# A change to a kernel

A Trainium2 kernel in Tile for eight cores. Each change is traced through the code before it is run; then its result is given, and at the end why.

## The inputs

From the reference program:

~~~python
kernel_name = 'mk_seq_preln_d1_jaxref_r4_ec1551'
~~~

The reference program's inputs, by name, type and shape, before any split over the cores:

~~~text
L0_attn_x: bfloat16 [2, 4096, 256]
L0_attn_time_mix_k: bfloat16 [256]
L0_attn_time_mix_v: bfloat16 [256]
L0_attn_time_mix_r: bfloat16 [256]
L0_attn_W_k: bfloat16 [256, 256]
L0_attn_W_v: bfloat16 [256, 256]
L0_attn_W_r: bfloat16 [256, 256]
L0_attn_W_o: bfloat16 [256, 256]
L0_attn_time_decay: bfloat16 [256]
L0_attn_time_first: bfloat16 [256]
L0_ffn_w1_w: bfloat16 [1024, 256]
L0_ffn_w1_s: bfloat16 [1024]
L0_ffn_w2_w: bfloat16 [1024, 256]
L0_ffn_w2_s: bfloat16 [1024]
L0_ffn_h1_w: bfloat16 [1024, 1024]
L0_ffn_h1_s: bfloat16 [1024]
L0_ffn_h2_w: bfloat16 [1024, 1024]
L0_ffn_h2_s: bfloat16 [1024]
L0_ffn_w3_w: bfloat16 [256, 1024]
L0_ffn_w3_s: bfloat16 [256]
~~~

## The kernel

This version passes the check below.

~~~python
import numpy as np
import ml_dtypes
import concourse.bass as bass
from concourse import mybir
F32 = mybir.dt.float32
BF16 = mybir.dt.bfloat16
ACT = mybir.ActivationFunctionType
ALU = mybir.AluOpType
AX = mybir.AxisListType
CH = 256
NCH = 4
STARTS = [0, 1024]
GROUPS = [(0, 256), (256, 1024)]
NEG = -1.0e30
EM30 = float(np.exp(-30.0))
LN_EPS = 1e-5
PFX = "L0_attn_"
FFX = "L0_ffn_"
def input_shard_spec():
    return {"L0_attn_x": ("core_a", None, None)}
def _chunk_start(j, q):
    return j * CH if q == 0 else STARTS[1] + j * 3 * CH + (q - 1) * CH
def _tables():
    rows = []
    for pid in range(8):
        b, j = pid // 4, pid % 4
        row = [0.0 if j == 0 else 1.0, 1.0, 0.0, 0.0]
        for e in range(2):
            me = _chunk_start(j, e)
            slots = [(r, 0) for r in range(8)]
            if e:
                slots += [(r, q) for r in range(8) for q in (1, 2, 3)]
            cnt, bias, ok = [], [], []
            for r, q in slots:
                end = _chunk_start(r % 4, q) + CH
                good = r // 4 == b and end <= me
                cnt.append(float(me - end) if good else 0.0)
                bias.append(0.0 if good else NEG)
                ok.append(1.0 if good else 0.0)
            row += cnt + bias + ok
        rows.append(row)
    return np.array(rows, dtype=np.float32)
def kernel(tc, ins, outs):
    nc = tc.nc
    x_in = ins["L0_attn_x"]
    out = outs[0]
    groups = [list(range(8))]
    tab_np = _tables()
    ntab = tab_np.shape[1]
    tab_d = nc.inline_tensor(tab_np, name="ranktab")
    rev = (CH - 1 - np.arange(CH, dtype=np.float32))[None]
    rev_d = nc.inline_tensor(rev.astype(ml_dtypes.bfloat16), name="revtab")
    idb_d = nc.inline_tensor(np.eye(128, dtype=np.float32).astype(ml_dtypes.bfloat16), name="idb")
    idf_d = nc.inline_tensor(np.eye(128, dtype=np.float32), name="idf")
    pid = nc.scalar.partition_id()
    j = nc.scalar.snap(pid % 4)
    gpid = nc.gpsimd.partition_id()
    spid = nc.sync.partition_id()
    sj = nc.sync.snap(spid % 4)
    from contextlib import ExitStack
    with ExitStack() as es:
        P1 = es.enter_context(tc.sbuf_pool(name="persist", bufs=1))
        PW = es.enter_context(tc.sbuf_pool(name="work", bufs=2))
        PO = es.enter_context(tc.sbuf_pool(name="work1", bufs=1))
        PA = es.enter_context(tc.tile_pool(name="acc", bufs=4, space=bass.MemoryType.PSUM))
        PT = es.enter_context(tc.tile_pool(name="att", bufs=4, space=bass.MemoryType.PSUM))
        idb = P1.tile([128, 128], BF16, name="idb")
        idf = P1.tile([128, 128], F32, name="idf")
        xs = [P1.tile([128, 2, 256], BF16, name="xs%d" % q) for q in range(4)]
        xh = P1.tile([2, 256], BF16, name="xh")
        tab = P1.tile([128, ntab], F32, name="tab")
        revt = P1.tile([1, CH], BF16, name="revt")
        wdec2 = P1.tile([1, 256], BF16, name="wdec2")
        vecA = P1.tile([10, 128], BF16, name="vecA")
        vecB = P1.tile([32, 128], BF16, name="vecB")
        s3b = P1.tile([128, 256], BF16, name="s3b")
        def x_tile(t):
            return xs[t // 2][:, t % 2, :]
        def wT(nm, rows, cols):
            t = P1.tile([128, cols // 128, rows], BF16, name="T_" + nm)
            nc.sync.dma_start_transpose(out=t[:], in_=ins[nm][:, :])
            return t
        ENG = mybir.EngineType
        nc.sync.dma_start(out=idb[:], in_=idb_d[:, :])
        nc.sync.dma_start(out=wdec2[:], in_=ins[PFX + "time_decay"][:].unsqueeze(0))
        nc.sync.dma_start(out=revt[:], in_=rev_d[:, :])
        WkT = wT(PFX + "W_k", 256, 256)
        WvT = wT(PFX + "W_v", 256, 256)
        nc.scalar.dma_start(out=xs[0][:], in_=x_in[0, bass.ds(j * CH, CH), :].rearrange("(t p) d -> p t d", p=128))
        nc.scalar.dma_start(out=xh[0:1, :], in_=x_in[0, bass.ds((j * CH + 4095) % 4096, 1), :])
        nc.scalar.dma_start(out=xh[1:2, :], in_=x_in[0, bass.ds(j * (3 * CH) + (STARTS[1] - 1), 1), :])
        def load_x(q):
            nc.sync.dma_start(
                out=xs[q][:],
                in_=x_in[0, bass.ds(sj * (3 * CH) + (STARTS[1] + (q - 1) * CH), CH), :].rearrange("(t p) d -> p t d", p=128),
            )
        load_x(1)
        WrT = wT(PFX + "W_r", 256, 256)
        load_x(2)
        load_x(3)
        WoT = wT(PFX + "W_o", 256, 256)
        mhalf = P1.tile([128, 8], F32, name="mhalf")
        zero = P1.tile([128, 256], BF16, name="zero")
        nc.vector.memset(zero[:], 0.0)
        nc.vector.memset(mhalf[:], -0.5)
        def loads_a():
            namesA = [PFX + "time_mix_k", PFX + "time_mix_v", PFX + "time_mix_r", PFX + "time_decay", PFX + "time_first"]
            for q, nm in enumerate(namesA):
                nc.gpsimd.dma_start(out=vecA[2 * q:2 * q + 2, :], in_=ins[nm][:].rearrange("(c p) -> c p", p=128))
            nc.gpsimd.dma_start(out=tab[:], in_=tab_d[bass.ds(gpid, 1), :].to_broadcast([128, ntab]))
        def load_b(q):
            if q < 4:
                nm = [FFX + "w1_s", FFX + "w2_s", FFX + "h1_s", FFX + "h2_s"][q]
                nc.gpsimd.dma_start(out=vecB[8 * q:8 * q + 8, :], in_=ins[nm][:].rearrange("(c p) -> c p", p=128))
            else:
                nc.gpsimd.dma_start(out=s3b[:], in_=ins[FFX + "w3_s"][:].unsqueeze(0).to_broadcast([128, 256]))
        def warm(k):
            for _ in range(2 * k):
                wp = PT.tile([128, 512], F32, name="wp", tag="att")
                nc.tensor.matmul(wp[:, 0:256], lhsT=zero[:, 0:128], rhs=zero[:], start=True, stop=True)
        def ln_stats(srcs, parts):
            nt = len(srcs)
            st = PW.tile([128, 2, 6], F32, name="st", tag="lnst", bufs=4)
            mv = PW.tile([128, 2, 2], F32, name="mv", tag="lnmv", bufs=4)
            ve = PW.tile([128, 2], F32, name="ve", tag="lnve", bufs=4)
            rs = PW.tile([128, 2], F32, name="rs", tag="lnrs", bufs=4)
            for t in range(nt):
                nc.vector.bn_stats(out=st[0:parts, t, :], in_=srcs[t])
            for t in range(nt):
                nc.vector.bn_aggr(out=mv[0:parts, t, :], in_=st[0:parts, t, :])
            nc.vector.tensor_scalar(out=ve[0:parts, 0:nt], in0=mv[0:parts, 0:nt, 1], scalar1=LN_EPS, scalar2=None, op0=ALU.add)
            nc.gpsimd.tensor_tensor(out=rs[0:parts, 0:nt], in0=ve[0:parts, 0:nt], in1=mhalf[0:parts, 0:nt], op=ALU.pow)
            return mv, rs
        def ln_apply(srcs, dsts, parts, stats):
            mv, rs = stats
            for t in range(len(srcs)):
                nc.vector.tensor_scalar(out=dsts[t], in0=srcs[t], scalar1=mv[0:parts, t, 0:1], scalar2=rs[0:parts, t:t + 1],
                                        op0=ALU.subtract, op1=ALU.mult)
        xnT = [P1.tile([128, 2, CH + 2], BF16, name="xnT%d" % i) for i in range(NCH)]
        def ln1_srcs(q):
            return [xs[q][:, t, :] for t in range(2)]
        xn1 = {}
        def ln1_apply(q, stats):
            xn1[q] = PW.tile([128, 2, 256], BF16, name="xn", tag="xn")
            ln_apply(ln1_srcs(q), [xn1[q][:, t, :] for t in range(2)], 128, stats)
        def ln1_flip(q):
            ps = PT.tile([128, 2, 512], BF16, name="tps", tag="att")
            for t in range(2):
                for d in range(2):
                    nc.tensor.transpose(ps[:, d, t * 128:(t + 1) * 128], xn1[q][:, t, d * 128:(d + 1) * 128], idb[:])
            return ps
        def ln1_out(q, ps, copy):
            copy(xnT[q][:, :, 1:CH + 1], ps[:, :, 0:CH])
            if 0 < q < NCH - 1:
                nc.gpsimd.tensor_copy(xnT[q + 1][:, :, 0:1], xnT[q][:, :, CH:CH + 1])
        V = P1.tile([128, 44], F32, name="V")
        omm = P1.tile([128, 8], F32, name="omm")
        c12 = P1.tile([128, 8], F32, name="c12")
        cgl = P1.tile([128, 8], F32, name="cgl")
        wdec = [V[:, 6 + pt:7 + pt] for pt in range(2)]
        mixw = {}
        def vectors_a():
            vps = PT.tile([128, 512], BF16, name="vps", tag="att")
            nc.tensor.transpose(vps[:, 0:10], vecA[:], idb[0:10, 0:10])
            nc.vector.tensor_copy(V[:, 0:10], vps[:, 0:10])
            nc.vector.tensor_scalar(out=omm[:, 0:6], in0=vps[:, 0:6], scalar1=-1.0, scalar2=1.0, op0=ALU.mult, op1=ALU.add)
            nc.vector.tensor_tensor(out=omm[:, 6:8], in0=V[:, 6:8], in1=V[:, 8:10], op=ALU.add)
            nc.vector.tensor_scalar(out=omm[:, 6:8], in0=omm[:, 6:8], scalar1=0.5, scalar2=None, op0=ALU.mult)
        def mix(q, nm, W, eng):
            cur = P1.tile([128, 2, 256], BF16, name="cur_" + nm)
            prv = W
            for d in range(2):
                for dst, sc in ((cur, V), (prv, omm)):
                    c = sc[:, 2 * q + d:2 * q + d + 1]
                    if eng is nc.scalar:
                        nc.scalar.activation(dst[:, d, :], W[:, d, :], ACT.Copy, scale=c)
                    else:
                        eng.tensor_scalar(out=dst[:, d, :], in0=W[:, d, :], scalar1=c, scalar2=None, op0=ALU.mult)
            mixw[nm] = (cur, prv)
        def vectors_b():
            vps = PT.tile([128, 512], BF16, name="vpsb", tag="att")
            nc.tensor.transpose(vps[:, 0:32], vecB[:], idb[0:32, 0:32])
            nc.vector.tensor_copy(V[:, 10:42], vps[:, 0:32])
            nc.vector.tensor_scalar(out=c12[:], in0=V[:, 10:18], scalar1=0.5, scalar2=None, op0=ALU.mult)
            nc.vector.tensor_tensor(out=cgl[:], in0=c12[:], in1=V[:, 18:26], op=ALU.mult)
        xnh = P1.tile([2, 256], BF16, name="xnh")
        def halo_out():
            ps = PT.tile([128, 2, 512], BF16, name="hps", tag="att")
            for d in range(2):
                nc.tensor.transpose(ps[:, d, 0:2], xnh[:, d * 128:(d + 1) * 128], idb[0:2, 0:2])
            for e in range(2):
                nc.vector.tensor_scalar(out=xnT[e][:, :, 0:1], in0=ps[:, :, e:e + 1], scalar1=tab[:, e:e + 1], scalar2=None, op0=ALU.mult)
        kS = P1.tile([128, 2, NCH * CH], F32, name="kS")
        vS = P1.tile([128, 2, NCH * CH], BF16, name="vS")
        rS = P1.tile([128, 2, NCH * CH], BF16, name="rS")
        cat = [P1.tile([128, 1, 4], F32, name="cat0"), P1.tile([128, 3, 4], F32, name="cat1")]
        def proj(q, nm, decay=False):
            cur, prv = mixw[nm]
            ps = PA.tile([128, 2, CH], F32, name="pr", tag="acc")
            for pt in range(2):
                c = slice(pt * 128, (pt + 1) * 128)
                for d in range(2):
                    nc.tensor.matmul(ps[:, pt, :], lhsT=cur[:, d, c], rhs=xnT[q][:, d, 1:CH + 1], start=d == 0, stop=False)
                    nc.tensor.matmul(ps[:, pt, :], lhsT=prv[:, d, c], rhs=xnT[q][:, d, 0:CH], start=False, stop=(d == 1 and not decay))
                if decay:
                    nc.tensor.matmul(ps[:, pt, :], lhsT=wdec2[:, c], rhs=revt[:], start=False, stop=True)
            return ps
        def toks(q):
            return slice(q * CH, (q + 1) * CH)
        kk, vv, nmx, ex = {}, {}, {}, {}
        def chunk_cat(q):
            return cat[0][:, 0, :] if q == 0 else cat[1][:, q - 1, :]
        def pre_kv(q):
            kk[q] = proj(q, "k", decay=True)
            vv[q] = proj(q, "v")
        def pre_max(q):
            ct = chunk_cat(q)
            nmx[q] = PW.tile([128, 2], F32, name="nm", tag="nm")
            nc.vector.tensor_reduce(out=ct[:, 0:2], in_=kk[q][:], axis=AX.X, op=ALU.max)
            nc.vector.tensor_scalar(out=nmx[q][:], in0=ct[:, 0:2], scalar1=-1.0, scalar2=None, op0=ALU.mult)
        def pre_exp(q):
            ex[q] = PW.tile([128, 2, CH], F32, name="ex", tag="ex")
            for pt in range(2):
                nc.scalar.activation(ex[q][:, pt, :], kk[q][:, pt, :], ACT.Exp, bias=nmx[q][:, pt:pt + 1])
        def pre_sum(q):
            ct = chunk_cat(q)
            jk = PW.tile([128, CH], BF16, name="jk", tag="jk", bufs=1)
            for pt in range(2):
                nc.vector.scalar_tensor_tensor(out=jk[:], in0=ex[q][:, pt, :], scalar=EM30, in1=vv[q][:, pt, :],
                                               op0=ALU.max, op1=ALU.mult, accum_out=ct[:, 2 + pt:3 + pt])
        def pre_vs(q):
            nc.scalar.copy(vS[:, :, toks(q)], vv[q][:])
        def pre(q):
            pre_kv(q)
            pre_max(q)
            pre_exp(q)
            pre_vs(q)
            pre_sum(q)
        def keys(q):
            kp = proj(q, "k")
            nc.scalar.copy(kS[:, :, toks(q)], kp[:])
        def gates(q):
            rp = proj(q, "r")
            th = PW.tile([128, 2, CH], BF16, name="th", tag="th", bufs=1)
            nc.scalar.activation(th[:], rp[:], ACT.Tanh, scale=0.5)
            return th
        def gates_out(q, th):
            nc.gpsimd.tensor_scalar(out=rS[:, :, toks(q)], in0=th[:], scalar1=0.5, scalar2=0.5, op0=ALU.mult, op1=ALU.add)
        NS = [8, 32]
        B = [P1.tile([128, 2, n], F32, name="B%d" % e) for e, n in enumerate(NS)]
        OK = [P1.tile([128, 2, n], F32, name="OK%d" % e) for e, n in enumerate(NS)]
        P0 = [P1.tile([128, 2], F32, name="P0%d" % e) for e in range(2)]
        Q0 = [P1.tile([128, 2], F32, name="Q0%d" % e) for e in range(2)]
        states = P1.tile([128, 4, 32], F32, name="states")
        rcv = [P1.tile([32, 128], F32, name="rcv0"), P1.tile([96, 128], F32, name="rcv1")]
        def state_tables(e):
            o, n = (4, 4 + 3 * NS[0])[e], NS[e]
            for pt in range(2):
                nc.vector.scalar_tensor_tensor(out=B[e][:, pt, :], in0=tab[:, o:o + n], scalar=wdec[pt],
                                               in1=tab[:, o + n:o + 2 * n], op0=ALU.mult, op1=ALU.add)
                nc.gpsimd.tensor_copy(OK[e][:, pt, :], tab[:, o + 2 * n:o + 3 * n])
        def exchange(e):
            nr = (4, 12)[e]
            tp = PT.tile([128, 512], F32, name="xps", tag="att")
            snd = P1.tile([nr, 128], F32, name="snd%d" % e)
            nc.tensor.transpose(tp[0:nr, 0:128], cat[e][:].rearrange("p h s -> p (h s)"), idf[:])
            nc.vector.tensor_copy(snd[:], tp[0:nr, 0:128])
            with tc.collective(replica_groups=groups, shared_outs=[rcv[e][:]], sems=1) as cc:
                (sem,) = cc.sems
                inc = cc.remote_dma_broadcast_einops(rcv[e][:], snd[:], remote_sem=sem, repeat="R p f -> S (R p) f")
                cc.wait_inc(sem, inc, acquire=[rcv[e][:]])
        def compose(e):
            nr, n0, n = (32, 96)[e], (0, 8)[e], NS[e]
            bp = PT.tile([128, 512], F32, name="bps", tag="att")
            nc.tensor.transpose(bp[:, 0:nr], rcv[e][:], idf[0:nr, 0:nr])
            nc.vector.tensor_copy(states[:, :, n0:n], bp[:, 0:nr].rearrange("p (n s) -> p s n", s=4))
            W = PW.tile([128, 2, 32], F32, name="W", tag="cw")[:, :, 0:n]
            E = PW.tile([128, 2, 32], F32, name="E", tag="ce")[:, :, 0:n]
            nc.vector.tensor_tensor(out=W, in0=states[:, 0:2, 0:n], in1=B[e][:], op=ALU.add)
            nc.vector.tensor_reduce(out=P0[e][:], in_=W, axis=AX.X, op=ALU.max)
            nc.vector.tensor_tensor(out=W, in0=W, in1=P0[e][:].unsqueeze(2).to_broadcast([128, 2, n]), op=ALU.subtract)
            nc.scalar.activation(E, W, ACT.Exp)
            return E
        def compose_q(e, E):
            n = NS[e]
            nc.vector.scalar_tensor_tensor(out=E, in0=E, scalar=EM30, in1=OK[e][:], op0=ALU.max, op1=ALU.mult)
            nc.vector.tensor_tensor(out=E, in0=E, in1=states[:, 2:4, 0:n], op=ALU.mult)
            nc.vector.tensor_reduce(out=Q0[e][:], in_=E, axis=AX.X, op=ALU.add)
            nc.vector.tensor_copy(Q[e][:, :, 0], Q0[e][:])
        Pt = [P1.tile([128, 2, b - a + 2], F32, name="Pt%d" % e) for e, (a, b) in enumerate(GROUPS)]
        Q = [P1.tile([128, 2, b - a + 2], BF16, name="Q%d" % e) for e, (a, b) in enumerate(GROUPS)]
        x1 = P1.tile([128, 8, 256], F32, name="x1")
        xn2T = [P1.tile([128, 2, CH], BF16, name="xn2T%d" % i) for i in range(NCH)]
        GD = [P1.tile([128, 2, b - a], F32, name="GD%d" % e) for e, (a, b) in enumerate(GROUPS)]
        GA = [P1.tile([128, 2, 2, b - a], F32, name="GA%d" % e) for e, (a, b) in enumerate(GROUPS)]
        def scan_p(e, o):
            a = GROUPS[e][0]
            if o == 0:
                nc.vector.tensor_copy(Pt[e][:, :, 0], P0[e][:])
            for pt in range(2):
                nc.vector.tensor_tensor_scan(out=Pt[e][:, pt, o + 1:o + CH + 1], data0=wdec[pt].to_broadcast([128, CH]),
                                             data1=kS[:, pt, a + o:a + o + CH],
                                             initial=P0[e][:, pt:pt + 1] if o == 0 else Pt[e][:, pt, o:o + 1], op0=ALU.add, op1=ALU.max)
        def diffs(e, o):
            a = GROUPS[e][0]
            for pt in range(2):
                nc.vector.scalar_tensor_tensor(out=GD[e][:, pt, o:o + CH], in0=kS[:, pt, a + o:a + o + CH], scalar=wdec[pt],
                                               in1=Pt[e][:, pt, o:o + CH], op0=ALU.subtract, op1=ALU.subtract)
            nc.vector.tensor_scalar(out=GA[e][:, 0, :, o:o + CH], in0=GD[e][:, :, o:o + CH], scalar1=0.0, scalar2=30.0, op0=ALU.max, op1=ALU.min)
            nc.vector.tensor_scalar(out=GA[e][:, 1, :, o:o + CH], in0=GD[e][:, :, o:o + CH], scalar1=0.0, scalar2=-30.0, op0=ALU.min, op1=ALU.max)
        def exps(e, lo, hi):
            nc.scalar.activation(GA[e][:, 1, :, lo:hi], GA[e][:, 1, :, lo:hi], ACT.Exp)
            nc.scalar.activation(GA[e][:, 0, :, lo:hi], GA[e][:, 0, :, lo:hi], ACT.Exp, scale=-1.0)
        def sig(i):
            e = min(i, 1)
            o = i * CH - GROUPS[e][0]
            th = PW.tile([128, 2, CH], F32, name="sg", tag="ex")
            for pt in range(2):
                nc.scalar.activation(th[:, pt, :], GD[e][:, pt, o:o + CH], ACT.Tanh, bias=omm[:, 6 + pt:7 + pt], scale=0.5)
            return th
        def mixes(i, th):
            tk = toks(i)
            eng = nc.gpsimd if i > 1 else nc.vector
            SG = PW.tile([128, 2, CH], BF16, name="SG", tag="SG")
            AL = PW.tile([128, 2, CH], BF16, name="AL", tag="AL")
            nc.vector.tensor_scalar(out=SG[:], in0=th[:], scalar1=0.5, scalar2=0.5, op0=ALU.mult, op1=ALU.add)
            eng.tensor_tensor(out=SG[:], in0=SG[:], in1=rS[:, :, tk], op=ALU.mult)
            eng.tensor_tensor(out=AL[:], in0=rS[:, :, tk], in1=SG[:], op=ALU.subtract)
            eng.tensor_tensor(out=SG[:], in0=SG[:], in1=vS[:, :, tk], op=ALU.mult)
            return SG, AL
        def attend(i, SA, between=(None, None)):
            e = min(i, 1)
            o = i * CH - GROUPS[e][0]
            tk, loc = toks(i), slice(o, o + CH)
            A, C = GA[e][:, 0, :, loc], GA[e][:, 1, :, loc]
            SG, AL = SA
            S = PW.tile([128, 2, CH], BF16, name="S", tag="S")
            nc.vector.tensor_tensor(out=C, in0=C, in1=vS[:, :, tk], op=ALU.mult)
            for pt in range(2):
                nc.vector.tensor_tensor_scan(out=Q[e][:, pt, o + 1:o + CH + 1], data0=A[:, pt, :], data1=C[:, pt, :],
                                             initial=Q0[e][:, pt:pt + 1] if o == 0 else Q[e][:, pt, o:o + 1], op0=ALU.mult, op1=ALU.add)
            nc.vector.tensor_tensor(out=S[:], in0=Q[e][:, :, loc], in1=AL[:], op=ALU.mult)
            nc.vector.tensor_tensor(out=S[:], in0=S[:], in1=SG[:], op=ALU.add)
            for t in range(2):
                op = PT.tile([128, 512], F32, name="op", tag="att")
                for d in range(2):
                    nc.tensor.matmul(op[:, 0:256], lhsT=S[:, d, t * 128:(t + 1) * 128], rhs=WoT[:, d, :], start=d == 0, stop=d == 1)
                if t == 0 and between[0]:
                    between[0]()
                nc.vector.tensor_tensor(out=x1[:, 2 * i + t, :], in0=op[:, 0:256], in1=xs[i][:, t, :], op=ALU.add)
            xn = PW.tile([128, 2, 256], BF16, name="xn2", tag="xn")
            rows = [x1[:, 2 * i + t, :] for t in range(2)]
            st = ln_stats(rows, 128)
            if between[1]:
                between[1]()
            ln_apply(rows, [xn[:, t, :] for t in range(2)], 128, st)
            tp = PT.tile([128, 2, 512], BF16, name="tps2", tag="att")
            for t in range(2):
                for d in range(2):
                    nc.tensor.transpose(tp[:, d, t * 128:(t + 1) * 128], xn[:, t, d * 128:(d + 1) * 128], idb[:])
            nc.vector.tensor_copy(xn2T[i][:], tp[:, :, 0:CH])
        hid = {}
        def gate(i):
            a, b = toks(i).start, toks(i).stop
            n = b - a
            hA = PW.tile([128, 8, 256], BF16, name="hA", tag="hA")
            hid[i, 0] = hA
            for m in range(8):
                c = slice(m * 128, (m + 1) * 128)
                u = PA.tile([128, 512], F32, name="a", tag="acc")
                g = PA.tile([128, 512], F32, name="g", tag="acc")
                for d in range(2):
                    nc.tensor.matmul(u[:, 0:n], lhsT=w1T[:, d, c], rhs=xn2T[i][:, d, :], start=d == 0, stop=d == 1)
                for d in range(2):
                    nc.tensor.matmul(g[:, 0:n], lhsT=w2T[:, d, c], rhs=xn2T[i][:, d, :], start=d == 0, stop=d == 1)
                th = PW.tile([128, 256], F32, name="fth", tag="fth")
                nc.scalar.activation(th[:, 0:n], u[:, 0:n], ACT.Tanh, scale=c12[:, m:m + 1])
                nc.vector.scalar_tensor_tensor(out=th[:, 0:n], in0=th[:, 0:n], scalar=1.0, in1=u[:, 0:n], op0=ALU.add, op1=ALU.mult)
                nc.vector.scalar_tensor_tensor(out=hA[:, m, 0:n], in0=g[:, 0:n], scalar=cgl[:, m:m + 1], in1=th[:, 0:n], op0=ALU.mult, op1=ALU.mult)
        def hidden(i, lay):
            a, b = toks(i).start, toks(i).stop
            n = b - a
            W, so = ((h1T, 26), (h2T, 34))[lay]
            src = hid[i, lay]
            dst = PW.tile([128, 8, 256], BF16, name="hB", tag="hB%d" % lay)
            hid[i, lay + 1] = dst
            for m in range(8):
                u = PA.tile([128, 512], F32, name="a2", tag="acc")
                for k in range(8):
                    nc.tensor.matmul(u[:, 0:n], lhsT=W[:, k, m * 128:(m + 1) * 128], rhs=src[:, k, 0:n], start=k == 0, stop=k == 7)
                nc.scalar.activation(dst[:, m, 0:n], u[:, 0:n], ACT.Gelu, scale=V[:, so + m:so + m + 1])
        rcvs = [P1.tile([128, 8, CH // 128, 256], BF16, name="orcv%d" % i) for i in range(NCH)]
        def final(i, cc):
            a, b = toks(i).start, toks(i).stop
            nt, t0 = (b - a) // 128, a // 128
            src = hid[i, 2]
            osb = PW.tile([128, nt, 256], BF16, name="osb", tag="osb")
            for t in range(nt):
                u = PA.tile([128, 512], F32, name="a3", tag="acc")
                for k in range(8):
                    nc.tensor.matmul(u[:, 0:256], lhsT=src[:, k, t * 128:(t + 1) * 128], rhs=w3s[:, k, :], start=k == 0, stop=k == 7)
                nc.vector.tensor_tensor(out=osb[:, t, :], in0=u[:, 0:256], in1=x1[:, t0 + t, :], op=ALU.add)
            rcv = rcvs[i]
            inc = cc.remote_dma_broadcast_einops(rcv[:], osb[:], remote_sem=cc.sems[i], repeat="R p t f -> S p R t f")
            cc.wait_inc(cc.sems[i], inc, acquire=[rcv[:]])
            for q in range(2):
                for jj in range(4):
                    r0 = _chunk_start(jj, i)
                    eng = (nc.sync, nc.scalar)[jj % 2 if i == NCH - 1 else 0]
                    eng.dma_start(out=out[q, r0:r0 + b - a, :].rearrange("(t p) d -> p t d", p=128), in_=rcv[:, q * 4 + jj, :, :])
        es.enter_context(tc.manual_schedule(engines={ENG.Pool}))
        with tc.manual_schedule(engines={ENG.DVE, ENG.Activation, ENG.PE}):
            dummy = PW.tile([128, 2], F32, name="dummy", tag="dummy", bufs=1)
            nc.scalar.activation(dummy[:], mhalf[:, 0:2], ACT.Exp)
            loads_a()
            warm(9)
            s0 = ln_stats(ln1_srcs(0), 128)
            vectors_a()
            mix(0, "k", WkT, nc.scalar)
            warm(2)
            ln1_apply(0, s0)
            load_b(0)
            load_b(1)
            sh = ln_stats([xh[:]], 2)
            p0 = ln1_flip(0)
            warm(4)
            ln1_out(0, p0, nc.vector.tensor_copy)
            mix(1, "v", WvT, nc.vector)
            nc.gpsimd.dma_start(out=idf[:], in_=idf_d[:, :])
            ln_apply([xh[:]], [xnh[:]], 2, sh)
            halo_out()
            mix(2, "r", WrT, nc.scalar)
            pre_kv(0)
            s1 = ln_stats(ln1_srcs(1), 128)
            pre_max(0)
            pre_exp(0)
            keys(0)
            s2 = ln_stats(ln1_srcs(2), 128)
            th0 = gates(0)
            pre_sum(0)
            state_tables(0)
            exchange(0)
            w1T = wT(FFX + "w1_w", 1024, 256)
            w2T = wT(FFX + "w2_w", 1024, 256)
            h1T = wT(FFX + "h1_w", 1024, 1024)
            h2T = wT(FFX + "h2_w", 1024, 1024)
            gates_out(0, th0)
            pre_vs(0)
            s3 = ln_stats(ln1_srcs(3), 128)
            for q, st in ((1, s1), (2, s2), (3, s3)):
                ln1_apply(q, st)
                ln1_out(q, ln1_flip(q), nc.scalar.copy)
            load_b(2)
            load_b(3)
            load_b(4)
            E = compose(0)
            scan_p(0, 0)
            pre_kv(1)
            diffs(0, 0)
            th = sig(0)
            exps(0, 0, CH)
            compose_q(0, E)
            keys(1)
            SA = mixes(0, th)
            th1 = gates(1)
            gates_out(1, th1)
            state_tables(1)
            attend(0, SA, (lambda: (pre_max(1), pre_exp(1), pre_vs(1)), lambda: pre_sum(1)))
            vectors_b()
        gate(0)
        pre(2)
        pre(3)
        exchange(1)
        w3T = wT(FFX + "w3_w", 256, 1024)
        w3s = w3T
        E = compose(1)
        scan_p(1, 0)
        compose_q(1, E)
        diffs(1, 0)
        th = sig(1)
        exps(1, 0, CH)
        for q in (2, 3):
            keys(q)
            gates_out(q, gates(q))
        hidden(0, 0)
        attend(1, mixes(1, th))
        for k in range(8):
            nc.gpsimd.tensor_tensor(out=w3s[:, k, :], in0=w3T[:, k, :], in1=s3b[:], op=ALU.mult)
        hidden(0, 1)
        with tc.collective(replica_groups=groups, shared_outs=[r[:] for r in rcvs], sems=NCH) as cc:
            final(0, cc)
            for o in (CH, 2 * CH):
                scan_p(1, o)
                diffs(1, o)
            exps(1, CH, 3 * CH)
            for i in range(1, NCH):
                gate(i)
                hidden(i, 0)
                if i + 1 < NCH:
                    attend(i + 1, mixes(i + 1, sig(i + 1)))
                hidden(i, 1)
                final(i, cc)
~~~

## The check

Each version is built for the chip and then run in the instruction-level simulator with its race detector on. The run must end, and the outputs must be finite and agree with the reference within bounds. A version can fail by a data race, a semaphore race, a deadlock, NaN or inf, wrong values, a read of memory that it has not written, or a refusal by the build. The simulator fills memory that was never written with NaN and refuses most reads of bytes that still belong to an earlier tile. Tile gives a tile its slot at its first write; tiles of one tag take their slots in the order in which the code first writes them, while other ready work may be reordered; a deadlock over slots is found when the kernel is built.

## Change 1, to the kernel above

~~~diff
--- before.py
+++ after.py
@@ -11,6 +11,7 @@
 NCH = 4
 STARTS = [0, 1024]
 GROUPS = [(0, 256), (256, 1024)]
+SUB = [(0, 128), (128, 256), (256, 512), (512, 768), (768, 1024)]
 NEG = -1.0e30
 EM30 = float(np.exp(-30.0))
 LN_EPS = 1e-5
@@ -63,7 +64,8 @@
         PW = es.enter_context(tc.sbuf_pool(name="work", bufs=2))
         PO = es.enter_context(tc.sbuf_pool(name="work1", bufs=1))
         PA = es.enter_context(tc.tile_pool(name="acc", bufs=4, space=bass.MemoryType.PSUM))
-        PT = es.enter_context(tc.tile_pool(name="att", bufs=4, space=bass.MemoryType.PSUM))
+        PG = es.enter_context(tc.tile_pool(name="gt", bufs=2, space=bass.MemoryType.PSUM))
+        PT = es.enter_context(tc.tile_pool(name="att", bufs=2, space=bass.MemoryType.PSUM))
         idb = P1.tile([128, 128], BF16, name="idb")
         idf = P1.tile([128, 128], F32, name="idf")
         xs = [P1.tile([128, 2, 256], BF16, name="xs%d" % q) for q in range(4)]
@@ -241,7 +243,7 @@
             nc.scalar.copy(kS[:, :, toks(q)], kp[:])
         def gates(q):
             rp = proj(q, "r")
-            th = PW.tile([128, 2, CH], BF16, name="th", tag="th", bufs=1)
+            th = PW.tile([128, 2, CH], BF16, name="th", tag="th", bufs=2)
             nc.scalar.activation(th[:], rp[:], ACT.Tanh, scale=0.5)
             return th
         def gates_out(q, th):
@@ -290,85 +292,99 @@
         Pt = [P1.tile([128, 2, b - a + 2], F32, name="Pt%d" % e) for e, (a, b) in enumerate(GROUPS)]
         Q = [P1.tile([128, 2, b - a + 2], BF16, name="Q%d" % e) for e, (a, b) in enumerate(GROUPS)]
         x1 = P1.tile([128, 8, 256], F32, name="x1")
-        xn2T = [P1.tile([128, 2, CH], BF16, name="xn2T%d" % i) for i in range(NCH)]
+        xn2T = [P1.tile([128, 2, b - a], BF16, name="xn2T%d" % i) for i, (a, b) in enumerate(SUB)]
         GD = [P1.tile([128, 2, b - a], F32, name="GD%d" % e) for e, (a, b) in enumerate(GROUPS)]
         GA = [P1.tile([128, 2, 2, b - a], F32, name="GA%d" % e) for e, (a, b) in enumerate(GROUPS)]
-        def scan_p(e, o):
-            a = GROUPS[e][0]
+        def where(i):
+            a, b = SUB[i]
+            e = 0 if b <= GROUPS[0][1] else 1
+            return e, a - GROUPS[e][0], b - a, slice(a, b)
+        def scan_p(i):
+            e, o, n, tk = where(i)
             if o == 0:
                 nc.vector.tensor_copy(Pt[e][:, :, 0], P0[e][:])
             for pt in range(2):
-                nc.vector.tensor_tensor_scan(out=Pt[e][:, pt, o + 1:o + CH + 1], data0=wdec[pt].to_broadcast([128, CH]),
-                                             data1=kS[:, pt, a + o:a + o + CH],
+                nc.vector.tensor_tensor_scan(out=Pt[e][:, pt, o + 1:o + n + 1], data0=wdec[pt].to_broadcast([128, n]),
+                                             data1=kS[:, pt, tk],
                                              initial=P0[e][:, pt:pt + 1] if o == 0 else Pt[e][:, pt, o:o + 1], op0=ALU.add, op1=ALU.max)
-        def diffs(e, o):
-            a = GROUPS[e][0]
-            for pt in range(2):
-                nc.vector.scalar_tensor_tensor(out=GD[e][:, pt, o:o + CH], in0=kS[:, pt, a + o:a + o + CH], scalar=wdec[pt],
-                                               in1=Pt[e][:, pt, o:o + CH], op0=ALU.subtract, op1=ALU.subtract)
-            nc.vector.tensor_scalar(out=GA[e][:, 0, :, o:o + CH], in0=GD[e][:, :, o:o + CH], scalar1=0.0, scalar2=30.0, op0=ALU.max, op1=ALU.min)
-            nc.vector.tensor_scalar(out=GA[e][:, 1, :, o:o + CH], in0=GD[e][:, :, o:o + CH], scalar1=0.0, scalar2=-30.0, op0=ALU.min, op1=ALU.max)
-        def exps(e, lo, hi):
+        def diffs(i):
+            e, o, n, tk = where(i)
+            loc = slice(o, o + n)
+            for pt in range(2):
+                nc.vector.scalar_tensor_tensor(out=GD[e][:, pt, loc], in0=kS[:, pt, tk], scalar=wdec[pt],
+                                               in1=Pt[e][:, pt, loc], op0=ALU.subtract, op1=ALU.subtract)
+            nc.vector.tensor_scalar(out=GA[e][:, 0, :, loc], in0=GD[e][:, :, loc], scalar1=0.0, scalar2=30.0, op0=ALU.max, op1=ALU.min)
+            nc.vector.tensor_scalar(out=GA[e][:, 1, :, loc], in0=GD[e][:, :, loc], scalar1=0.0, scalar2=-30.0, op0=ALU.min, op1=ALU.max)
+        def exps(i, j=None):
+            e, lo, n, _ = where(i)
+            if j is not None:
+                n = where(j)[1] + where(j)[2] - lo
+            hi = lo + n
             nc.scalar.activation(GA[e][:, 1, :, lo:hi], GA[e][:, 1, :, lo:hi], ACT.Exp)
             nc.scalar.activation(GA[e][:, 0, :, lo:hi], GA[e][:, 0, :, lo:hi], ACT.Exp, scale=-1.0)
         def sig(i):
-            e = min(i, 1)
-            o = i * CH - GROUPS[e][0]
+            e, o, n, _ = where(i)
             th = PW.tile([128, 2, CH], F32, name="sg", tag="ex")
             for pt in range(2):
-                nc.scalar.activation(th[:, pt, :], GD[e][:, pt, o:o + CH], ACT.Tanh, bias=omm[:, 6 + pt:7 + pt], scale=0.5)
+                nc.scalar.activation(th[:, pt, 0:n], GD[e][:, pt, o:o + n], ACT.Tanh, bias=omm[:, 6 + pt:7 + pt], scale=0.5)
             return th
         def mixes(i, th):
-            tk = toks(i)
-            eng = nc.gpsimd if i > 1 else nc.vector
-            SG = PW.tile([128, 2, CH], BF16, name="SG", tag="SG")
-            AL = PW.tile([128, 2, CH], BF16, name="AL", tag="AL")
-            nc.vector.tensor_scalar(out=SG[:], in0=th[:], scalar1=0.5, scalar2=0.5, op0=ALU.mult, op1=ALU.add)
-            eng.tensor_tensor(out=SG[:], in0=SG[:], in1=rS[:, :, tk], op=ALU.mult)
-            eng.tensor_tensor(out=AL[:], in0=rS[:, :, tk], in1=SG[:], op=ALU.subtract)
-            eng.tensor_tensor(out=SG[:], in0=SG[:], in1=vS[:, :, tk], op=ALU.mult)
+            e, o, n, tk = where(i)
+            eng = nc.gpsimd if i > 2 else nc.vector
+            SG = PW.tile([128, 2, CH], BF16, name="SG", tag="SG")[:, :, 0:n]
+            AL = PW.tile([128, 2, CH], BF16, name="AL", tag="AL")[:, :, 0:n]
+            nc.vector.tensor_scalar(out=SG, in0=th[:, :, 0:n], scalar1=0.5, scalar2=0.5, op0=ALU.mult, op1=ALU.add)
+            eng.tensor_tensor(out=SG, in0=SG, in1=rS[:, :, tk], op=ALU.mult)
+            eng.tensor_tensor(out=AL, in0=rS[:, :, tk], in1=SG, op=ALU.subtract)
+            eng.tensor_tensor(out=SG, in0=SG, in1=vS[:, :, tk], op=ALU.mult)
             return SG, AL
-        def attend(i, SA, between=(None, None)):
-            e = min(i, 1)
-            o = i * CH - GROUPS[e][0]
-            tk, loc = toks(i), slice(o, o + CH)
+        def values(i):
+            e, o, n, tk = where(i)
+            C = GA[e][:, 1, :, o:o + n]
+            nc.vector.tensor_tensor(out=C, in0=C, in1=vS[:, :, tk], op=ALU.mult)
+        def attend(i, SA, between=(None, None, None)):
+            e, o, n, tk = where(i)
+            loc = slice(o, o + n)
             A, C = GA[e][:, 0, :, loc], GA[e][:, 1, :, loc]
             SG, AL = SA
-            S = PW.tile([128, 2, CH], BF16, name="S", tag="S")
-            nc.vector.tensor_tensor(out=C, in0=C, in1=vS[:, :, tk], op=ALU.mult)
-            for pt in range(2):
-                nc.vector.tensor_tensor_scan(out=Q[e][:, pt, o + 1:o + CH + 1], data0=A[:, pt, :], data1=C[:, pt, :],
+            S = PW.tile([128, 2, CH], BF16, name="S", tag="S")[:, :, 0:n]
+            for pt in range(2):
+                nc.vector.tensor_tensor_scan(out=Q[e][:, pt, o + 1:o + n + 1], data0=A[:, pt, :], data1=C[:, pt, :],
                                              initial=Q0[e][:, pt:pt + 1] if o == 0 else Q[e][:, pt, o:o + 1], op0=ALU.mult, op1=ALU.add)
-            nc.vector.tensor_tensor(out=S[:], in0=Q[e][:, :, loc], in1=AL[:], op=ALU.mult)
-            nc.vector.tensor_tensor(out=S[:], in0=S[:], in1=SG[:], op=ALU.add)
-            for t in range(2):
-                op = PT.tile([128, 512], F32, name="op", tag="att")
+            nc.vector.tensor_tensor(out=S, in0=Q[e][:, :, loc], in1=AL, op=ALU.mult)
+            nc.vector.tensor_tensor(out=S, in0=S, in1=SG, op=ALU.add)
+            t0, nt = tk.start // 128, n // 128
+            ops = PT.tile([128, 512], F32, name="op", tag="att")
+            for t in range(nt):
                 for d in range(2):
-                    nc.tensor.matmul(op[:, 0:256], lhsT=S[:, d, t * 128:(t + 1) * 128], rhs=WoT[:, d, :], start=d == 0, stop=d == 1)
-                if t == 0 and between[0]:
-                    between[0]()
-                nc.vector.tensor_tensor(out=x1[:, 2 * i + t, :], in0=op[:, 0:256], in1=xs[i][:, t, :], op=ALU.add)
+                    nc.tensor.matmul(ops[:, t * 256:(t + 1) * 256], lhsT=S[:, d, t * 128:(t + 1) * 128], rhs=WoT[:, d, :], start=d == 0, stop=d == 1)
+            if between[0]:
+                between[0]()
+            for t in range(nt):
+                nc.vector.tensor_tensor(out=x1[:, t0 + t, :], in0=ops[:, t * 256:(t + 1) * 256], in1=xs[(t0 + t) // 2][:, (t0 + t) % 2, :], op=ALU.add)
             xn = PW.tile([128, 2, 256], BF16, name="xn2", tag="xn")
-            rows = [x1[:, 2 * i + t, :] for t in range(2)]
+            rows = [x1[:, t0 + t, :] for t in range(nt)]
             st = ln_stats(rows, 128)
             if between[1]:
                 between[1]()
-            ln_apply(rows, [xn[:, t, :] for t in range(2)], 128, st)
+            ln_apply(rows, [xn[:, t, :] for t in range(nt)], 128, st)
             tp = PT.tile([128, 2, 512], BF16, name="tps2", tag="att")
-            for t in range(2):
+            for t in range(nt):
                 for d in range(2):
                     nc.tensor.transpose(tp[:, d, t * 128:(t + 1) * 128], xn[:, t, d * 128:(d + 1) * 128], idb[:])
-            nc.vector.tensor_copy(xn2T[i][:], tp[:, :, 0:CH])
+            if between[2]:
+                between[2]()
+            nc.vector.tensor_copy(xn2T[i][:], tp[:, :, 0:n])
         hid = {}
         def gate(i):
-            a, b = toks(i).start, toks(i).stop
+            a, b = SUB[i]
             n = b - a
             hA = PW.tile([128, 8, 256], BF16, name="hA", tag="hA")
             hid[i, 0] = hA
             for m in range(8):
                 c = slice(m * 128, (m + 1) * 128)
-                u = PA.tile([128, 512], F32, name="a", tag="acc")
-                g = PA.tile([128, 512], F32, name="g", tag="acc")
+                ug = PG.tile([128, 2, 256], F32, name="ug", tag="gt")
+                u, g = ug[:, 0, :], ug[:, 1, :]
                 for d in range(2):
                     nc.tensor.matmul(u[:, 0:n], lhsT=w1T[:, d, c], rhs=xn2T[i][:, d, :], start=d == 0, stop=d == 1)
                 for d in range(2):
@@ -378,7 +394,7 @@
                 nc.vector.scalar_tensor_tensor(out=th[:, 0:n], in0=th[:, 0:n], scalar=1.0, in1=u[:, 0:n], op0=ALU.add, op1=ALU.mult)
                 nc.vector.scalar_tensor_tensor(out=hA[:, m, 0:n], in0=g[:, 0:n], scalar=cgl[:, m:m + 1], in1=th[:, 0:n], op0=ALU.mult, op1=ALU.mult)
         def hidden(i, lay):
-            a, b = toks(i).start, toks(i).stop
+            a, b = SUB[i]
             n = b - a
             W, so = ((h1T, 26), (h2T, 34))[lay]
             src = hid[i, lay]
@@ -389,9 +405,9 @@
                 for k in range(8):
                     nc.tensor.matmul(u[:, 0:n], lhsT=W[:, k, m * 128:(m + 1) * 128], rhs=src[:, k, 0:n], start=k == 0, stop=k == 7)
                 nc.scalar.activation(dst[:, m, 0:n], u[:, 0:n], ACT.Gelu, scale=V[:, so + m:so + m + 1])
-        rcvs = [P1.tile([128, 8, CH // 128, 256], BF16, name="orcv%d" % i) for i in range(NCH)]
+        rcvs = [P1.tile([128, 8, (b - a) // 128, 256], BF16, name="orcv%d" % i) for i, (a, b) in enumerate(SUB)]
         def final(i, cc):
-            a, b = toks(i).start, toks(i).stop
+            a, b = SUB[i]
             nt, t0 = (b - a) // 128, a // 128
             src = hid[i, 2]
             osb = PW.tile([128, nt, 256], BF16, name="osb", tag="osb")
@@ -405,8 +421,8 @@
             cc.wait_inc(cc.sems[i], inc, acquire=[rcv[:]])
             for q in range(2):
                 for jj in range(4):
-                    r0 = _chunk_start(jj, i)
-                    eng = (nc.sync, nc.scalar)[jj % 2 if i == NCH - 1 else 0]
+                    r0 = _chunk_start(jj, a // CH) + a % CH
+                    eng = (nc.sync, nc.scalar)[jj % 2 if i == len(SUB) - 1 else 0]
                     eng.dma_start(out=out[q, r0:r0 + b - a, :].rearrange("(t p) d -> p t d", p=128), in_=rcv[:, q * 4 + jj, :, :])
         es.enter_context(tc.manual_schedule(engines={ENG.Pool}))
         with tc.manual_schedule(engines={ENG.DVE, ENG.Activation, ENG.PE}):
@@ -454,49 +470,68 @@
             load_b(3)
             load_b(4)
             E = compose(0)
-            scan_p(0, 0)
+            scan_p(0)
             pre_kv(1)
-            diffs(0, 0)
+            diffs(0)
             th = sig(0)
-            exps(0, 0, CH)
+            exps(0)
             compose_q(0, E)
             keys(1)
+            scan_p(1)
             SA = mixes(0, th)
-            th1 = gates(1)
-            gates_out(1, th1)
+            thg = gates(1)
+            gates_out(1, thg)
+            values(0)
             state_tables(1)
-            attend(0, SA, (lambda: (pre_max(1), pre_exp(1), pre_vs(1)), lambda: pre_sum(1)))
+            th1 = []
+            attend(0, SA, (lambda: (diffs(1), th1.append(sig(1)), exps(1), keys(2), th1.append(gates(2))),
+                           lambda: th1.append(mixes(1, th1[0])),
+                           lambda: values(1)))
+            gates_out(2, th1[1])
             vectors_b()
         gate(0)
+        attend(1, th1[2])
+        pre_max(1)
+        pre_exp(1)
+        pre_vs(1)
+        pre_sum(1)
         pre(2)
         pre(3)
+        hidden(0, 0)
+        gate(1)
         exchange(1)
         w3T = wT(FFX + "w3_w", 256, 1024)
         w3s = w3T
+        keys(3)
+        gates_out(3, gates(3))
         E = compose(1)
-        scan_p(1, 0)
+        scan_p(2)
         compose_q(1, E)
-        diffs(1, 0)
-        th = sig(1)
-        exps(1, 0, CH)
-        for q in (2, 3):
-            keys(q)
-            gates_out(q, gates(q))
-        hidden(0, 0)
-        attend(1, mixes(1, th))
+        diffs(2)
+        th = sig(2)
+        exps(2)
+        values(2)
+        SA = mixes(2, th)
+        hidden(0, 1)
         for k in range(8):
             nc.gpsimd.tensor_tensor(out=w3s[:, k, :], in0=w3T[:, k, :], in1=s3b[:], op=ALU.mult)
-        hidden(0, 1)
-        with tc.collective(replica_groups=groups, shared_outs=[r[:] for r in rcvs], sems=NCH) as cc:
+        attend(2, SA)
+        with tc.collective(replica_groups=groups, shared_outs=[r[:] for r in rcvs], sems=len(SUB)) as cc:
             final(0, cc)
-            for o in (CH, 2 * CH):
-                scan_p(1, o)
-                diffs(1, o)
-            exps(1, CH, 3 * CH)
-            for i in range(1, NCH):
-                gate(i)
+            hidden(1, 0)
+            gate(2)
+            hidden(1, 1)
+            final(1, cc)
+            for i in (3, 4):
+                scan_p(i)
+                diffs(i)
+            exps(3, 4)
+            for i in range(2, len(SUB)):
+                if i + 1 < len(SUB):
+                    values(i + 1)
+                    attend(i + 1, mixes(i + 1, sig(i + 1)))
                 hidden(i, 0)
-                if i + 1 < NCH:
-                    attend(i + 1, mixes(i + 1, sig(i + 1)))
+                if i + 1 < len(SUB):
+                    gate(i + 1)
                 hidden(i, 1)
                 final(i, cc)
~~~

### Trace

1. Hunks in order.
 - `SUB`: five spans, 128, 128, 256, 256, 256 tokens.
 - Pools: `att` bufs 4 to 2, new PSUM pool `gt` bufs 2, `acc` stays 4.
 - `gates`: tag `th` bufs 1 to 2.
 - `xn2T` and `rcvs` become per-SUB lists.
 - `scan_p`, `diffs`, `exps`, `sig`, `mixes` index through `where(i)`; the gpsimd mixes start at i > 2.
 - `values(i)` takes the C multiply out of `attend`.
 - `attend`: one `ops` bank for both t, and a three-part `between`.
 - `gate`: `u` and `g` share one `ug` bank.
 - `final`: new row offset; queue choice uses `len(SUB)`; sems 4 to 5.
 - Main sequence reordered: `keys(2)`, `gates(2)` inside `attend(0)`, chunk 1's reductions after `attend(1)`, and a new final loop.

2. PSUM space. The largest tiles are 2 KiB each: `pr` is 2*256*4, `ug` 2*256*4, `tps` 2*512*2, `op` 512*4. Banks: 4 + 2 + 2 = 8, and the chip has 8. It fits.

3. SBUF space. Growth is 1 KiB (`th`). Is the total near the limit? Bytes per partition, each tile rounded up to 32:
 - idb to s3b 7936 (tab is 124 floats, 496 to 512); four W tiles 4096; w1, w2, h1, h2, w3 45056. Sum 57088.
 - mhalf, zero 544; xnT 4*1056 = 4224; V, omm, c12, cgl 288; cur 3072; xnh 512. Sum 65728.
 - kS, vS, rS 16384; cat 96; B, OK 640; P0, Q0 128; states 512; rcv, snd 2048. Sum 85536.
 - Pt 2080 + 6176; Q 1056 + 3104; x1 8192; xn2T 2*512 + 3*1024 = 4096; GD 8192; GA 16384; rcvs 2*4096 + 3*8192 = 32768. Sum 167584.
 - Work: LN stats 640, xn 2048, nm 64, ex 4096, jk 512, th 2048, cw and ce 1024, SG/AL/S 6144, hA 8192, fth 2048, hB0 and hB1 16384, osb 2048, dummy 32 = 45280.
 - Total 212864. The Trainium skill's SBUF page gives 224 KiB minus 16 KiB of descriptor scratch, about 208 KiB = 212992. It fits by 128 bytes. Any hidden constant tile of the builder would matter, but none is printed. The sum closes, thinly.

4. Index helpers. `where(0)` = (0, 0, 128, 0:128); `where(1)` = (0, 128, 128, 128:256); `where(2)` = (1, 0, 256, 256:512); `where(4)` = (1, 512, 256, 768:1024). `scan_p(1)` writes Pt[0] columns 129:257 of 258, with initial column 128, the last one `scan_p(0)` wrote. `exps(3, 4)`: lo = 256, n = 512 + 256 - 256 = 512, hi = 768, the width of GA[1]. In bounds.

5. Does every `attend` find C already multiplied, exactly once? `values(0)` follows `exps(0)`; `values(1)` sits in `between[2]` after `exps(1)` in `between[0]`; `values(2)` follows `exps(2)` and `pre_vs(1)`; the loop at i = 2, 3 calls `values(3)`, `values(4)` after `exps(3, 4)`. Each runs once, before its scan.

6. Producers of moved reads. SUB 1 reads kS, vS, rS columns 128:256, from `keys(0)`, `pre_vs(0)`, `gates_out(0)`, all earlier. `keys(2)` needs xnT[2], filled by `ln1_out(2)`, with its column 0 copied by `ln1_out(1)`. SUB 2 uses rS from `gates_out(1)`; SUB 3 and 4 use `gates_out(2)` and `gates_out(3)`. cat[1] is filled by `pre_max(1)`, `pre_sum(1)`, `pre(2)`, `pre(3)` before `exchange(1)`. `th1` is [sig, gates(2), mixes(1)] by append order, so `th1[1]` and `th1[2]` are right.

7. Slots of `acc` in the fixed-order block. kk1 and vv1 now stay alive until after `attend(1)`, while keys1, gates1, keys2, gates2 are written. Does `keys(2)` wait for kk1, whose last reader `pre_exp(1)` is later on ACT? With strict rotation it would wait for `pre_exp(1)`. The slot allocator instead takes slots from a free pool: kk1 and vv1 hold two, keys1 and gates1 the other two, and `nc.scalar.copy(kS...)` frees keys1's before keys2 needs it. gates2 takes gates1's after its Tanh. At kk1 itself, kk0, keys0, gates0 and vv0 have all had their readers earlier in the code. Closed by the free pool.

8. `acc` afterwards: kk2 and vv2 take the slots of keys2 and gates2; kk3 and vv3 wait for `pre_exp(1)`, `pre_vs(1)`, `pre_sum(1)`, earlier in the code. Those need an `ex` slot: ex0, sg0, sg1 have had their readers. `hidden(0, 0)` needs `gate(0)`, which uses only `gt`. No cycle.

9. `att` with two slots. p0 is held over `warm(4)`, whose eight tiles use the other slot; `ln1_out(0)` on DVE depends on no warm tile. In `attend`, `ops` takes one, `tps2` the other; no callback uses `att`. Then vpsb, ops1, tps2, xps, bps follow, each released by a reader written before the next two. No wait points forward.

10. Other tags. `th`: thg and gates(2) can both live; `gates_out(1)` precedes on Pool, `gates_out(2)` follows `attend(0)`. `SG`/`AL`: the pair for 0 has had its last read before `mixes(1)`, and the pair for 2 comes after `attend(1)`. `hA`: `gate(2)` needs a slot freed by `hidden(0, 0)`, already written. hB0 and hB1 hold at most two each.

11. Shared bank in `gate`: the two groups are sequential. g's start clears the bits of the whole bank, but the Trainium skill's PSUM page says bits, not data, and u has already stopped, so u's sums stand. `ops` is the same: t = 0 finishes d = 1 before t = 1 starts. ACT and DVE reads against PE writes in one bank belong to one tile, and bank-level dependencies serialize them. VectorE takes one PSUM operand in each: `u` with `th`, `g` with `th`, `ops` with `xs`. Legal.

12. Order on Pool: gates_out(1), OK copies, pow of `attend(0)`, gates_out(2), pow of `attend(1)`, exchange(1), gates_out(3), the w3s products, pow of `attend(2)`, then the sends, with `mixes(3)`, `mixes(4)` and the pows of `attend(3)` and `attend(4)` between them. Does any wait on something later? `mixes(1)` and `mixes(2)` run on DVE; gates_out(3) waits for `keys(3)`/`gates(3)` on `acc`, after `hidden(0, 0)`. The w3s products wait for w3T and s3b. All earlier. Bodies on gpsimd touch SBUF only.

13. Residual and transposes. x1[t0 + t] uses xs[(t0 + t)//2][:, (t0 + t) % 2]: t0 = 0, 1, 2, 4, 6 gives xs 0, 0, 1, 2, 3. For n = 128 only tp[:, d, 0:128] is written and tp[:, :, 0:128] is read; `rows` has length 1. hA, hB and fth are read only to 0:n.

14. Final: r0 for SUB 1 is `_chunk_start(jj, 0) + 128`, 128 rows; SUB 2 to 4 give chunks 1 to 3 at offset 0. osb [128, 1, 256] and rcv [128, 8, 1, 256] agree with the pattern. Five sems serve indices 0 to 4, one wait each. finals run 0, 1, 2, 3, 4, each after `hidden(i, 1)`. Unseen: any cap of the builder on sems.

15. Weighing. No definite fault was found. The riskiest new access is the acc write of `keys(2)` while kk1 and vv1 live, closed by the copy of `keys(1)` that frees a slot. The thinnest margin is SBUF, 128 bytes by the padded sum. The forecast is a pass, with a space refusal as the main alternative.

Verdict before the run: it passes the check (chance of passing: 75 in 100).

### Result

The version was refused by the build.

~~~text
ValueError: Not enough space for pool "work" with 44.21875 kb per partition, max_allocated=0 in MemoryType.SB. There was 44.1875 kb per partition left
Pool allocated at kernel.py:79
~~~

## Trying a fix

The message asks 44.21875 kb, 45280 bytes, for pool "work" and finds 44.1875 kb, 45248 bytes, left: 32 short. Step 3 sums "work" to the same 45280. Its 167584 for "persist" plus 45248 gives 212832, so the real ceiling likely lies 160 bytes under the assumed 212992. The change's `bufs=2` on tag `th` adds 1024 bytes; before it "work" needed 44256. The second `th` slot belongs to the new overlap of `gates(1)` and `gates(2)`, so a repair should keep it and free idle bytes. `cw` and `ce` hold two 256-byte slots each, though `compose(0)` and `compose_q(0, E)` are over before `compose(1)`: one slot each suffices. `xnh` costs 512 bytes, although `xh` is not read raw after its normalisation and can hold the result. Together 1024 bytes return.

~~~diff
--- before.py
+++ after.py
@@ -186,9 +186,8 @@
             nc.vector.tensor_scalar(out=c12[:], in0=V[:, 10:18], scalar1=0.5, scalar2=None, op0=ALU.mult)
             nc.vector.tensor_tensor(out=cgl[:], in0=c12[:], in1=V[:, 18:26], op=ALU.mult)
-        xnh = P1.tile([2, 256], BF16, name="xnh")
         def halo_out():
             ps = PT.tile([128, 2, 512], BF16, name="hps", tag="att")
             for d in range(2):
-                nc.tensor.transpose(ps[:, d, 0:2], xnh[:, d * 128:(d + 1) * 128], idb[0:2, 0:2])
+                nc.tensor.transpose(ps[:, d, 0:2], xh[:, d * 128:(d + 1) * 128], idb[0:2, 0:2])
             for e in range(2):
                 nc.vector.tensor_scalar(out=xnT[e][:, :, 0:1], in0=ps[:, :, e:e + 1], scalar1=tab[:, e:e + 1], scalar2=None, op0=ALU.mult)
@@ -277,6 +276,6 @@
             nc.tensor.transpose(bp[:, 0:nr], rcv[e][:], idf[0:nr, 0:nr])
             nc.vector.tensor_copy(states[:, :, n0:n], bp[:, 0:nr].rearrange("p (n s) -> p s n", s=4))
-            W = PW.tile([128, 2, 32], F32, name="W", tag="cw")[:, :, 0:n]
-            E = PW.tile([128, 2, 32], F32, name="E", tag="ce")[:, :, 0:n]
+            W = PW.tile([128, 2, 32], F32, name="W", tag="cw", bufs=1)[:, :, 0:n]
+            E = PW.tile([128, 2, 32], F32, name="E", tag="ce", bufs=1)[:, :, 0:n]
             nc.vector.tensor_tensor(out=W, in0=states[:, 0:2, 0:n], in1=B[e][:], op=ALU.add)
             nc.vector.tensor_reduce(out=P0[e][:], in_=W, axis=AX.X, op=ALU.max)
@@ -444,5 +443,5 @@
             mix(1, "v", WvT, nc.vector)
             nc.gpsimd.dma_start(out=idf[:], in_=idf_d[:, :])
-            ln_apply([xh[:]], [xnh[:]], 2, sh)
+            ln_apply([xh[:]], [xh[:]], 2, sh)
             halo_out()
             mix(2, "r", WrT, nc.scalar)
~~~

"work" falls to 44768 bytes and the space left rises to 45760, so 992 bytes stay free, as in the passing kernel. The single `cw` and `ce` slots wait only on readers written earlier. `xh` is overwritten element for element, after `sh` has read it. The refusal may have hidden a second fault: the `acc` slots while `kk[1]` and `vv[1]` stay alive, or the fifth semaphore. The trace closes the first; the second is unproved. Chance of passing: 80 in 100.

The patched version passed the check.

The run confirms that the build accepts the version and that the simulated outputs agree; the patched version was not run on a chip. It does not test the `cw`/`ce` and `xnh` hunks separately, and either alone returns more than 32 bytes. The patch cures the fault and keeps the whole change. It gives up double buffering between the two `compose` calls and the raw halo rows. `jk`, whose values nothing reads, holds another 512 bytes that could be reclaimed if its instruction were given another output of the same shape that may be overwritten.

## Why change 1 failed

The deciding rule is that each `PW` tag costs its `bufs` slots, every slot padded to 32 bytes, and that the sum must fit in what the persistent tiles leave. The build's refusal shows the limit, and the pool size it prints confirms the trace's padded count. Before the change the single `th` slot protected these lines; the resized `xn2T` and `rcvs` lists take as many bytes as the old ones.

On a chip. The build refuses this version, so no program exists and nothing reaches a chip.

The trace in hindsight. Step 3 went wrong at "It fits by 128 bytes." Its sums hold, and its figure for the work pool is the builder's own. The limit was assumed: 208 KiB taken as wholly free for the kernel's tiles, where the Trainium skill's SBUF page gives the figure only as approximate. The builder had 160 bytes fewer, and what holds them is not printed.

The step itself wrote "Any hidden constant tile of the builder would matter" and then closed. The change added 1024 bytes where the step's own sum had left 1152, so the margin could not bear a closed finding. Step 15 repeated the margin, yet ranked a refusal second.

The trace named no second fault, and the run showed none. The patched version leaves the reordered lines alone and passed, which bears out steps 7 and 8 on the `acc` slots; the five semaphores, left open in step 14, were accepted.

To carry over. When a change raises `bufs`, adds a tile or enlarges one in a nearly full SBUF, sum the padded tiles and do not call a remainder of a few hundred bytes below the approximate 208 KiB a settled fit: 160 bytes here were gone beyond the printed tiles, so 128 left over meant refusal, while the patched version, with 1152 left over by the same sum, fitted.
